# A change to a kernel

A Trainium2 kernel in raw Bass. Each change is traced through the code before it is run; then its result is given, and at the end why.

## The inputs

From the reference program:

~~~python
kernel_name = 'mk_seq_preln_d1_jaxref_r8_72e79f'
~~~

The reference program's inputs, by name, type and shape:

~~~text
L0_attn_x: float32 [2, 1024, 128]
L0_attn_W_attn: float32 [128, 384]
L0_attn_b_attn: float32 [384]
L0_attn_W_proj: float32 [128, 128]
L0_attn_b_proj: float32 [128]
L0_ffn_Wg: float32 [8, 128]
L0_ffn_W1: float32 [8, 512, 128]
L0_ffn_b1: float32 [8, 512]
L0_ffn_Wo: float32 [128, 256]
L0_ffn_bo: float32 [128]
~~~

## The kernel

This version passes the check below. Parts that the changes do not touch are left out, as marked.

~~~python
import concourse.bass as bass
from concourse import mybir
from contextlib import ExitStack
F32 = mybir.dt.float32
F32R = mybir.dt.float32r
U32 = mybir.dt.uint32
ALU = mybir.AluOpType
ACT = mybir.ActivationFunctionType
AX = mybir.AxisListType
P = 128
B, T, C = 2, 1024, 128
H, DH = 16, 8
WIN, POOLED, LEVELS = 64, 8, 4
NB = T // WIN
GH = 4
NG = H // GH
UNITS = B * NG
LK = LEVELS * POOLED
TT = T // P
SLOTS = 3
HR = GH * DH
VC = HR + GH
SR = SLOTS * HR
E, HID = 8, 256
TOPK = 2
LN_EPS, GATE_EPS = 1e-5, 1e-9
QSCALE = 1.0 / float(DH) ** 0.5
PAD = WIN
C_IDENT = 0
C_BAND = C_IDENT + P
C_POOLW = C_BAND + WIN
C_DEN = C_POOLW + 1
C_IOTA = C_DEN + GH
C_SPREAD = C_IOTA + E
C_HEAD = C_SPREAD + P
C_COLS = C_HEAD + GH
def shape_constants(np):
    c = np.zeros((P, C_COLS), np.float32)
    c[:, C_IDENT:C_IDENT + P] = np.eye(P)
    key, qry = np.arange(P)[:, None], np.arange(WIN)[None, :]
    c[:, C_BAND:C_BAND + WIN] = np.where((key > qry) & (key <= qry + WIN), np.finfo(np.float32).max, 0.0)
    weight = POOLED * 2.0 ** ((np.arange(P) % LK) // POOLED)
    c[:, C_POOLW] = weight
    for j in range(GH):
        c[j * LK:(j + 1) * LK, C_DEN + j] = weight[:LK]
    c[:, C_IOTA:C_IOTA + E] = np.arange(E)
    c[0:H, C_SPREAD:C_SPREAD + C] = np.arange(C)[None, :] // DH == np.arange(H)[:, None]
    for r in range(SR + 2 * GH):
        c[r, C_HEAD + r % GH] = 1.0
    return c
def weights_by_input(np, inputs):
    def paired(w, bias):
        rows = np.array(w, np.float32)
        rows[C - 1] = bias
        last = np.array(np.broadcast_to(w[C - 1], w.shape), np.float32)
        last[C - 1] = 0.0
        return rows, last
    def by_row(w):
        w = np.array(w, np.float32)
        for t in range(2):
            part = w[..., t * C:(t + 1) * C]
            part[...] = part.reshape(part.shape[:-1] + (NG, GH, DH)).swapaxes(-1, -2).reshape(part.shape).copy()
        return w
    wqkv, wqkv_last = paired(by_row(inputs["L0_attn_W_attn"]), by_row(inputs["L0_attn_b_attn"]))
    w1, w1_last = paired(np.asarray(inputs["L0_ffn_W1"]).transpose(2, 0, 1).reshape(C, E * 2 * HID), np.asarray(inputs["L0_ffn_b1"]).reshape(-1))
    wg, wg_last = paired(np.asarray(inputs["L0_ffn_Wg"]).T, 0.0)
    wo = np.asarray(inputs["L0_ffn_Wo"]).T.reshape(2, P, C).transpose(1, 0, 2)
    return {
        "x": inputs["L0_attn_x"], "wqkv": np.stack([wqkv, wqkv_last], 1), "w_proj": inputs["L0_attn_W_proj"], "b_proj": inputs["L0_attn_b_proj"],
        "wg": np.stack([wg, wg_last], 1), "w1": np.stack([w1.reshape(C, E, 2 * HID), w1_last.reshape(C, E, 2 * HID)], 2), "wo": wo,
        "b_o": inputs["L0_ffn_bo"], "shape_constants": shape_constants(np),
    }
GENERAL = {"xT", "qk", "kp", "v", "pv", "guard", "shiftT", "spread", "proj", "x2T", "gatelog", "hidT", "y"}
ACT_LAST = {"v", "hidT"}
ACT_FIRST = {"xT", "qk", "kp", "x2T"}
LAG = 3
GUARD_AT = [2, 0, 0, 5, 3, 1, 0]
HEADS_AT = {(u, (5 if u == NG - 1 else 6) + j): [(u + 2, j)] for u in range(UNITS - 2) if u + 2 != NG for j in range(GH)}
HEADS_AT.update({(NG - 1, 0): [(NG, 0), (NG, 1)], (NG - 1, 1): [(NG, 2), (NG, 3)]})
HEADS_BY_DVE = [("heads", 0, 2), ("heads", 0, 3)]
SPU = 2 + NB // 2
def schedule():
# ... lines 83 to 87 left out
    def mask():
        s.append(("mask",) + unmasked.pop(0))
    def attend():
        u, k = local.pop(0)
        s.append(("out", u, k))
        if k % 4 == 1:
            s.extend(norms)
            norms.clear()
        if k % 4 == 3:
            norms.append(("values", u, k // 4))
        if k == NB // 2 - 1:
            norms.append(("norm", u))
# ... lines 100 to 113 left out
    for u in range(UNITS):
# ... lines 115 to 133 left out
        if u % NG == NG - 1:
            mask()
            while local:
                if len(local) == 1 and u == NG - 1:
                    s.append(("pv", 1))
                attend()
            if u == UNITS - 1:
                s += norms + [("gate", 0, 3)]
            norms.clear()
    beside = {
        (0, 4): [("rden", 1)], (1, 4): [("spread", 1, 0), ("spread", 1, 1)], (3, 1): [("proj", 1, 0)],
        (3, 3): [("stat2", 1, 0)], (3, 5): [("proj", 1, 1)], (4, 2): [("stat2", 1, 1)], (4, 6): [("apply2", 1, 0)],
        (4, 7): [("apply2", 1, 1)], (5, 2): [("x2T", 1, 0)], (5, 4): [("x2T", 1, 1)], (6, 0): [("gatelog", 1, 0)],
# ... lines 147 to 149 left out
    for t in range(B * TT):
        for e in range(E):
            s.append(("hidden", t, e))
            s += beside.get((t, e), [])
            if t and e == 5:
                s.append(("hidT", t - 1))
            if t and e == 7:
                s.append(("y", t - 1))
    return s + [("hidT", B * TT - 1), ("y", B * TT - 1)]
SCHEDULE = schedule()
GEN = [s for s in SCHEDULE if s[0] in GENERAL]
GEN_AT = {s: n for n, s in enumerate(GEN)}
GEN_BANKS = 3
SCORE_BANKS = 3
HID_BANKS = 5
P_RING = 5
SIG_RING, TMP_RING = 3, 5
LAST_BY_PE = 2
LAST_EXPERTS = [(B * TT - 1, e) for e in range(E - LAST_BY_PE, E)]
STAGES = 3
LN_TILES = TT // 2
def build(nc, x_d, wqkv_d, wproj_d, bproj_d, wg_d, w1_d, wo_d, bo_d, const_d, out_d):
    ctx = ExitStack()
    with ctx:
        def sb(name, shape, dt=F32):
            return ctx.enter_context(nc.sbuf_tensor(name, shape, dt))
        def sem(name):
            return ctx.enter_context(nc.semaphore(name))
        const = sb("const", [P, C_COLS])
        ident = const[:, C_IDENT:C_IDENT + P]
        band = const[:, C_BAND:C_BAND + WIN]
        xres = sb("xres", [P, B * TT, C])
        xnorm = sb("xnorm", [P, B * TT, C])
        attT = sb("attT", [P, T])
        denom = sb("denom", [P, T])
        wqkv = attT[:, 0:6 * C].rearrange("p (n c) -> p n c", n=2)
        wqkv_hi = sb("wqkv_hi", [P, 3 * C], F32R)
        wqkv_lo = sb("wqkv_lo", [P, 3 * C], F32R)
        dcomp = sb("dcomp", [P, P])
# ... lines 189 to 194 left out
        pool_sum = [sb(f"pool_sum{l}", [P, T // (POOLED << l)]) for l in range(LEVELS)]
        xpool = sb("xpool", [P, NB, LEVELS, POOLED])
        xpool_hi = sb("xpool_hi", [P, NB, LK], F32R)
        xpool_lo = sb("xpool_lo", [P, NB, LK], F32R)
        arena = sb("arena", [P, 4, T], F32R)
        q_hi, q_lo, k_hi, k_lo = (arena[:, n, :] for n in range(4))
        kpool_hi = sb("kpool_hi", [P, NB * LK], F32R)
        kpool_lo = sb("kpool_lo", [P, NB * LK], F32R)
        vwin = sb("vwin", [P, NB, C])
        vpool = sb("vpool", [P, NB, NG, VC])
        qst = [sb(f"qst{i}", [P, T], F32R) for i in range(2)]
        qmk = [sb(f"qmk{i}", [P, GH, T], F32R) for i in range(2)]
# ... lines 207 to 209 left out
        vaug = [sb(f"vaug{i}", [P, NB // 2, GH, VC]) for i in range(2)]
        work = sb("work", [P, P_RING * 512 + 2 * NB * WIN])
        prob = [work[:, i * 512:(i + 1) * 512].rearrange("p (c j q) -> p c j q", c=2, j=GH) for i in range(P_RING)]
        probp = [work[:, P_RING * 512 + i * T:P_RING * 512 + (i + 1) * T].rearrange("p (c q) -> p c q", q=WIN) for i in range(2)]
# ... lines 214 to 223 left out
        w1_stage = [sb("w1_stage", [P, 2, 2 * HID]), sb("w1_stage2", [P, 2, 2 * HID]), xnorm[:, 0:TT, :].rearrange("p (n t) c -> p n (t c)", n=2)]
        w1T_hi = qmk[0][:, :, :].rearrange("p a (b n) -> p (a b) n", b=2)
        w1T_lo = arena[:, :, :].rearrange("p a (b n) -> p (a b) n", b=2)
        woT = sb("woT", [P, 2, C])
# ... lines 228 to 230 left out
        x2T = [(xT_hi, xT_lo), (kst[0], kst[1])]
        glog = sb("glog", [P, TT, E])
        gtop = sb("gtop", [P, TT, 8])
        gidx = sb("gidx", [P, TT, 8], U32)
        gidx_f = sb("gidx_f", [P, TT, TOPK])
        gexp = sb("gexp", [P, TT, E])
        gsel = sb("gsel", [P, 2, TT, E])
        gsum = sb("gsum", [P, 4, TT])
        comb = sb("comb", [P, B * TT, E])
        csum = sb("csum", [P, B * TT])
        ring = [work[:, i * HID:(i + 1) * HID] for i in range(SIG_RING + TMP_RING + 4)]
        sig, gtmp = ring[0:SIG_RING], ring[SIG_RING:SIG_RING + TMP_RING]
        gacc = ring[SIG_RING + TMP_RING:SIG_RING + TMP_RING + 2]
        hidT = [r.rearrange("p (a q) -> p a q", a=2) for r in ring[SIG_RING + TMP_RING + 2:]]
        ybias = sb("ybias", [P, C])
        yout = [sb(f"yout{i}", [P, C]) for i in range(2)]
        bank = [ctx.enter_context(nc.psum_tensor(f"bank{i}", [P, 512], F32)) for i in range(8)]
        def gen_bank(step):
            return bank[5 + GEN_AT[step] % GEN_BANKS]
        x_in = [sem(f"x_in{b}") for b in range(3)]
        const_in, wqkv_in, late_in = sem("const_in"), sem("wqkv_in"), sem("late_in")
        w1_in = [sem(f"w1_in{i}") for i in range(STAGES)]
        mask_done = sem("mask_done")
        xt_ready = sem("xt_ready")
        den_in, rden_ready, rden_in = sem("den_in"), sem("rden_ready"), sem("rden_in")
        zero_ready = sem("zero_ready")
        ones_ready = sem("ones_ready")
        heads_ready = sem("heads_ready")
        wqkv_ready = sem("wqkv_ready")
        gen_full = sem("gen_full")
        gen_hi = sem("gen_hi")
        gen_dve = sem("gen_dve")
        gen_act = sem("gen_act")
        veps_ready, rstd_ready, nmr_ready = sem("veps_ready"), sem("rstd_ready"), sem("nmr_ready")
        xn_ready, ln2_ready = sem("xn_ready"), sem("ln2_ready")
        xb_ready = sem("xb_ready")
        pool_ready = sem("pool_ready")
        shift_ready = sem("shift_ready")
        qst_in = [sem(f"qst_in{i}") for i in range(2)]
        kst_in = [sem(f"kst_in{i}") for i in range(2)]
        qmk_in = [sem(f"qmk_in{i}") for i in range(2)]
        pv_act = sem("pv_act")
        pkm_ready = sem("pkm_ready")
        shift_in = [sem(f"shift_in{i}") for i in range(2)]
        pks_in = sem("pks_in")
        score_full, exp_done, out_done, norm_done, vaug_ready = (sem(n) for n in ("score_full", "exp_done", "out_done", "norm_done", "vaug_ready"))
        w1_whole, w1_high, w1_ready = sem("w1_whole"), sem("w1_high"), sem("w1_ready")
        wg_ready = sem("wg_ready")
        gsub_ready, gexp_ready = sem("gsub_ready"), sem("gexp_ready")
        hid_full, sig_done, hid_done, acc_done = (sem(n) for n in ("hid_full", "sig_done", "hid_done", "acc_done"))
        out_sent = [sem(f"out_sent{i}") for i in range(2)]
        dve_step, pool_step = sem("dve_step"), sem("pool_step")
        def wait_gen_done(eng, step):
            kind = step[0] in ACT_LAST
            n = sum((s[0] in ACT_LAST) == kind for s in GEN[:GEN_AT[step] + 1])
            eng.wait_ge(gen_act if kind else gen_dve, n)
        def wait_gen_full(eng, step):
            eng.wait_ge(gen_full, GEN_AT[step] + 1)
        def wait_gen_hi(eng, step):
            eng.wait_ge(gen_hi, sum(s[0] in ACT_FIRST for s in GEN[:GEN_AT[step] + 1]))
        def wait_unit_loads(eng, u, *sems):
            for pair, n in sems:
                eng.wait_ge(pair[u % 2], 16 * n * (u // 2 + 1))
        def pv_part(eng, bk, ci, j):
            src = slice(ci * LK, (ci + 1) * LK)
            out = vpool[j * LK:(j + 1) * LK, ci:NB:4, :, j * DH:(j + 1) * DH]
            val = bk[src, :].rearrange("p (c g x) -> p c g x", c=4, g=NG)[:, :, :, j * DH:(j + 1) * DH]
            weight = const[src, C_POOLW:C_POOLW + 1]
            if ci >= 2:
                return eng.activation(out, val, ACT.Copy, scale=weight)
            return eng.tensor_scalar(out, val, weight, None, ALU.mult)
        def head_columns(eng, u, j):
            eng.wait_ge(pks_in, 48 * (u + 1))
            if u >= 2:
                eng.wait_ge(score_full, (u - 2) * SPU + 2)
            out = pkm[u % 2][0:SR, :, j, :]
            src = pks[:, :].bitcast(F32).rearrange("p (c k) -> p c k", k=LK)
            mine = const[0:SR, C_HEAD + j:C_HEAD + j + 1]
            if ("heads", u, j) in HEADS_BY_DVE:
                eng.tensor_scalar(out, src, mine, None, ALU.mult).then_inc(pkm_ready, 1)
            else:
                eng.activation(out, src, ACT.Copy, scale=mine).then_inc(pkm_ready, 1)
        PV_PARTS = [(ci, j) for ci in range(2) for j in range(GH)]
        QST, KST, QMK, SHIFT = (qst_in, 3), (kst_in, 3), (qmk_in, 4), (shift_in, 2)
        block = ctx.enter_context(nc.Block())
        @block.sync
        def _(sp):
            xv = x_d.rearrange("b (t p) c -> b p t c", p=P)
            sp.dma_start(xres[:, 0:TT // 2, :], xv[0, :, 0:TT // 2, :]).then_inc(x_in[0], 16)
            sp.dma_start(xres[:, TT // 2:TT, :], xv[0, :, TT // 2:TT, :]).then_inc(x_in[1], 16)
            sp.dma_start(const[:, :], const_d).then_inc(const_in, 16)
            sp.dma_start(xres[:, TT:2 * TT, :], xv[1]).then_inc(x_in[2], 16)
            sp.dma_start(wproj[:, :], wproj_d).then_inc(late_in, 16)
# ... lines 324 to 327 left out
            def move(dst, src):
                return sp.dma_start(dst.bitcast(F32), src.bitcast(F32))
            def load_w1(n):
                sp.dma_start(w1_stage[n % STAGES][:, :, :], w1_d[:, n]).then_inc(w1_in[n % STAGES], 16)
            def load_queries(u):
                b, g, s = u // NG, u % NG, u % 2
                rows = slice(g * HR, (g + 1) * HR)
                wait_gen_done(sp, ("qk", b, 0, 1))
                if u >= 2:
                    sp.wait_ge(score_full, (u - 2) * SPU + 2)
                    wait_unit_loads(sp, u - 2, QMK)
                for n, src in enumerate((q_hi, q_hi, q_lo)):
                    move(qst[s][n * HR:(n + 1) * HR, :], src[rows, :]).then_inc(qst_in[s], 16)
            def load_pooled(u):
                b, g, s = u // NG, u % NG, u % 2
                rows = slice(g * HR, (g + 1) * HR)
                if u:
                    sp.wait_ge(pkm_ready, GH * u)
                wait_gen_done(sp, ("kp", b))
                for n, src in enumerate((kpool_hi, kpool_lo, kpool_hi)):
                    move(pks[n * HR:(n + 1) * HR, :], src[rows, :]).then_inc(pks_in, 16)
            def load_stacks(u):
                load_queries(u)
                load_pooled(u)
            def load_keys(u):
                g, s = u % NG, u % 2
                rows = slice(g * HR, (g + 1) * HR)
                wait_gen_done(sp, ("qk", u // NG, 1, 1))
                if u >= 2:
                    sp.wait_ge(score_full, (u - 1) * SPU)
                for n, src in enumerate((k_hi, k_lo, k_hi)):
                    move(kst[s][n * HR:(n + 1) * HR, PAD:], src[rows, :]).then_inc(kst_in[s], 16)
            def load_head_queries(u):
                s = u % 2
                wait_unit_loads(sp, u, QST)
                if u < 2:
                    sp.wait_ge(zero_ready, 2 * u + 2)
                for j in range(GH):
                    move(qmk[s][j:SR:GH, j, :], qst[s][j:SR:GH, :]).then_inc(qmk_in[s], 16)
            def load_local(u):
                load_keys(u)
                load_head_queries(u)
            def load_shift(u):
                s = u % 2
                wait_gen_done(sp, ("shiftT", u))
                move(qmk[s][SR:SR + 2, :, :], nshiftT[:, :]).then_inc(shift_in[s], 16)
                move(qst[s][SR:SR + 2 * GH, :], nshiftT[:, :]).then_inc(shift_in[s], 16)
            def load_denominators(b):
                sp.wait_ge(norm_done, NG * (b + 1))
                for g in range(NG):
                    sp.dma_start(dcomp[g * HR:(g + 1) * HR, :], denom[g * HR:g * HR + GH, :]).then_inc(den_in, 16)
            def load_reciprocals(b):
                sp.wait_ge(rden_ready, b + 1)
                sp.dma_start(rden, dcomp[:, :]).then_inc(rden_in, 16)
# ... lines 382 to 420 left out
        def _(gp):
            steps = [0]
            def then(ins):
                steps[0] += 1
                ins.then_inc(pool_step, 1)
                gp.wait_ge(pool_step, steps[0])
            then(gp.memset(nhalf[:, :], -0.5))
            def rstd_of(n):
                cols = slice(LN_TILES * (n % 2), LN_TILES * (n % 2 + 1))
                gp.wait_ge(veps_ready, n + 1)
                gp.tensor_tensor(rstd[:, cols], veps[:, cols], nhalf[:, cols], ALU.pow).then_inc(rstd_ready, 1)
                if n >= 2 * B:
                    gp.wait_ge(rstd_ready, n + 1)
                    then(gp.tensor_tensor(nmr[:, cols], mv[:, cols, 0], rstd[:, cols], ALU.mult))
                    gp.tensor_scalar(nmr[:, cols], nmr[:, cols], -1.0, None, ALU.mult).then_inc(nmr_ready, 1)
            def add_bproj(b):
                gp.wait_ge(xn_ready, 2 * (b + 1))
                gp.wait_ge(late_in, 80)
                gp.tensor_tensor(xres[:, b * TT:(b + 1) * TT, :], xres[:, b * TT:(b + 1) * TT, :],
                                 bproj_b[:, :].unsqueeze(1).broadcast_to([P, TT, C]), ALU.add).then_inc(xb_ready, 1)
            def values_of(hu):
                u, h = hu // 2, hu % 2
                b, g = u // NG, u % NG
# ... lines 444 to 446 left out
                if hu >= 2:
                    gp.wait_ge(out_done, 4 * (hu - 1))
                half = NB // 2
                for j in range(GH):
# ... lines 451 to 453 left out
            def blank_keys(i):
                then(gp.memset(kst[i][:, 0:PAD].bitcast(F32), 0.0))
                gp.memset(kst[i][SR:SR + 2, :].bitcast(F32), 1.0).then_inc(zero_ready, 1)
                gp.wait_ge(zero_ready, 2 * i + 1)
            def blank_queries(i):
                gp.memset(qmk[i][:, :, :].bitcast(F32), 0.0).then_inc(zero_ready, 1)
                gp.wait_ge(zero_ready, 2 * i + 2)
            gp.memset(xnorm[:, :, C - 1:C], 1.0).then_inc(ones_ready, 1)
# ... lines 462 to 478 left out
            def whole_w1(n):
                st = w1_stage[n % STAGES]
                gp.wait_ge(w1_in[n % STAGES], 16 * (n // STAGES + 1))
                gp.tensor_tensor(st[:, 0, :], st[:, 0, :], st[:, 1, :], ALU.subtract).then_inc(w1_whole, 1)
# ... lines 483 to 506 left out
        def _(act):
# ... lines 508 to 514 left out
            for step in SCHEDULE:
# ... lines 516 to 536 left out
                elif kind == "v":
                    _, b, n = step
                    wait_gen_full(act, step)
                    if b:
                        act.wait_ge(vaug_ready, UNITS)
                    full = gen_bank(step)[:, :].rearrange("p (w c) -> p w c", w=4)
                    act.activation(vwin[:, 8 * n + 1:8 * n + 8:2, :], full, ACT.Copy)
                    act.activation(vwin[WIN:P, 8 * n:8 * n + 7:2, :], full[0:WIN], ACT.Copy)
                    k = 4 if n == 0 else 3
                    act.activation(vwin[0:WIN, 8 * n + 2:8 * n + 2 * k + 1:2, :], full[WIN:P, 0:k, :], ACT.Copy).then_inc(gen_act, 1)
                elif kind == "w1":
                    n = step[1]
# ... lines 549 to 572 left out
                elif kind == "score":
                    _, u, i = step
                    act.wait_ge(score_full, sc + 1)
                    if i < 2:
                        if u >= 2:
                            act.wait_ge(out_done, 8 * (u - 1))
                        act.activation(probp[u % 2][:, 8 * i:8 * (i + 1), :],
                                       bank[sc % SCORE_BANKS][:, :].rearrange("p (c q) -> p c q", q=WIN), ACT.Exp).then_inc(exp_done, 1)
                    else:
                        if lo >= P_RING:
                            act.wait_ge(out_done, lo - P_RING + 1)
                        act.activation(prob[lo % P_RING][:, :, :, :],
                                       bank[sc % SCORE_BANKS][:, :].rearrange("p (c j q) -> p c j q", c=2, j=GH), ACT.Exp).then_inc(exp_done, 1)
                        lo += 1
                    sc += 1
                elif kind == "norm":
# ... lines 589 to 594 left out
                    for e in range(2):
                        blocks = ob[:, :].rearrange("p (k q) -> p k q", q=WIN)
                        act.activation(by_parity[0][g * HR:(g + 1) * HR, :, e, :], blocks[64 * e:64 * e + HR], ACT.Copy)
                        ins = act.activation(by_parity[1][g * HR:g * HR + GH, :, e, :], blocks[64 * e + HR:64 * e + VC], ACT.Copy)
                    ins.then_inc(norm_done, 1)
                elif kind == "gate" and step[2] == 0:
                    act.wait_ge(gsub_ready, step[1] + 1)
                    act.activation(gexp[:, :, :], gexp[:, :, :], ACT.Exp).then_inc(gexp_ready, 1)
                elif kind == "hidden":
                    act.wait_ge(hid_full, hn + 1)
                    if hn == 0:
                        act.wait_ge(out_done, 8 * UNITS)
                    if hn >= SIG_RING:
                        act.wait_ge(hid_done, hn - SIG_RING + 1)
                    act.activation(sig[hn % SIG_RING][:, :], bank[hn % HID_BANKS][:, HID:2 * HID], ACT.Sigmoid).then_inc(sig_done, 1)
                    hn += 1
                elif kind == "hidT":
# ... lines 612 to 618 left out
        def _(dve):
            steps = [0]
            def then(ins):
                steps[0] += 1
                ins.then_inc(dve_step, 1)
                dve.wait_ge(dve_step, steps[0])
            def statistics(tiles):
                done = lns[0] - 1
                if done > 0:
                    dve.wait_ge(xn_ready, min(done, 2 * B))
                if done > 2 * B:
                    dve.wait_ge(ln2_ready, done - 2 * B)
                o = LN_TILES * (lns[0] % 2)
                for i, t in enumerate(tiles):
# ... lines 633 to 639 left out
            def normalise(tiles):
                o = LN_TILES * (lns[1] % 2)
                lns[1] += 1
                dve.wait_ge(rstd_ready, lns[1])
                for i, t in enumerate(tiles):
                    ins = dve.tensor_scalar(xnorm[:, t, 0:C - 1], xres[:, t, 0:C - 1], mv[:, o + i, 0:1], rstd[:, o + i:o + i + 1], ALU.subtract, ALU.mult)
                return ins
            def tiles_of(b, n):
                return range(b * TT + 4 * n, b * TT + 4 * n + 4)
            lns = [0, 0]
            def weights():
                dve.wait_ge(wqkv_in, 16)
                then(dve.tensor_tensor(wqkv[:, 0, :], wqkv[:, 0, :], wqkv[:, 1, :], ALU.subtract))
                then(dve.tensor_copy(wqkv_hi[:, :], wqkv[:, 0, :]))
                dve.tensor_tensor(wqkv_lo[:, :], wqkv[:, 0, :], wqkv_hi[:, :].bitcast(F32), ALU.subtract).then_inc(wqkv_ready, 1)
            def weight_columns():
                then(dve.tensor_copy(vpool[:, :, :, HR:VC].rearrange("p c g d -> p (c g) d"),
                                     const[:, C_DEN:C_DEN + GH].unsqueeze(1).broadcast_to([P, NB * NG, GH])))
            def gate(b, part):
                tiles = slice(b * TT, (b + 1) * TT)
                if part == 0:
                    wait_gen_done(dve, ("gatelog", b, 3))
                    for t in range(TT):
                        ins = dve.max(gtop[:, t, :], glog[:, t, :])
                    then(ins)
                    dve.tensor_tensor(gexp[:, :, :], glog[:, :, :], gtop[:, :, 0:1].broadcast_to([P, TT, E]), ALU.subtract).then_inc(gsub_ready, 1)
                if part == 1:
                    for t in range(TT):
                        ins = dve.max_index(gidx[:, t, :], gtop[:, t, :], glog[:, t, :])
                    then(ins)
                    then(dve.tensor_copy(gidx_f[:, :, :], gidx[:, :, 0:TOPK]))
                    for k in range(TOPK):
                        ins = dve.tensor_tensor(gsel[:, k, :, :], gidx_f[:, :, k:k + 1].broadcast_to([P, TT, E]),
                                                const[:, C_IOTA:C_IOTA + E].unsqueeze(1).broadcast_to([P, TT, E]), ALU.is_equal)
                    then(ins)
                if part == 2:
                    dve.wait_ge(gexp_ready, b + 1)
                    then(dve.tensor_reduce(gsum[:, 0, :], gexp[:, :, :], AX.X, ALU.add))
                    then(dve.reciprocal(gsum[:, 1, :], gsum[:, 0, :]))
                    dve.tensor_tensor(gexp[:, :, :], gexp[:, :, :], gsum[:, 1, :].unsqueeze(2).broadcast_to([P, TT, E]), ALU.mult)
                    then(dve.tensor_tensor(gsel[:, 0, :, :], gsel[:, 0, :, :], gsel[:, 1, :, :], ALU.add))
                    then(dve.tensor_tensor(gexp[:, :, :], gexp[:, :, :], gsel[:, 0, :, :], ALU.mult))
                if part == 3:
                    then(dve.tensor_reduce(gsum[:, 2, :], gexp[:, :, :], AX.X, ALU.add))
                    then(dve.tensor_scalar(gsum[:, 2, :], gsum[:, 2, :], GATE_EPS, None, ALU.add))
                    then(dve.reciprocal(gsum[:, 3, :], gsum[:, 2, :]))
                    then(dve.tensor_tensor(comb[:, tiles, :], gexp[:, :, :], gsum[:, 3, :].unsqueeze(2).broadcast_to([P, TT, E]), ALU.mult))
                    then(dve.tensor_reduce(csum[:, tiles], comb[:, tiles, :], AX.X, ALU.add))
            dve.memset(xT_hi[:, 0:PAD].bitcast(F32), 0.0)
            dve.memset(xT_lo[:, 0:PAD].bitcast(F32), 0.0)
            dve.memset(vpool[:, :, :, 0:HR].rearrange("p c g d -> p (c g) d"), 0.0)
            then(dve.memset(xpool[:, :, :, :], 0.0))
            hn = lo = 0
            for step in SCHEDULE:
                kind = step[0]
                if kind in GENERAL and kind not in ACT_LAST:
                    bk = gen_bank(step)
                    (wait_gen_hi if kind in ACT_FIRST else wait_gen_full)(dve, step)
                if kind == "weights":
                    weights()
                elif kind == "weight columns":
                    weight_columns()
                elif kind == "stat":
                    _, b, n = step
                    dve.wait_ge(x_in[n if b == 0 else 2], 16)
                    statistics(tiles_of(b, n))
                elif kind == "apply":
                    normalise(tiles_of(*step[1:])).then_inc(xn_ready, 1)
                elif kind == "xT":
                    _, b, n = step
                    if b:
# ... lines 711 to 715 left out
                elif kind == "pool":
                    wait_gen_done(dve, ("xT", step[1], 1))
                    for l in range(1, LEVELS):
                        pair = pool_sum[l - 1][:, :].rearrange("p (a two) -> p a two", two=2)
# ... lines 720 to 738 left out
                elif kind == "pv":
# ... lines 740 to 745 left out
                    pv_part(dve, bk, *PV_PARTS[-1]).then_inc(gen_dve, 1)
                elif kind == "guard":
                    _, u, m = step
                    if u and m == 0:
                        dve.wait_ge(shift_ready, u)
                    sc = bk[:, :].rearrange("p (i c j l k) -> p i c j l k", i=2, c=2, l=LEVELS, k=POOLED)
# ... lines 752 to 754 left out
                    mx = lmax[:, 2 * m:2 * m + 2, :, 0]
                    dve.tensor_reduce(mx[0:WIN, :, :], sc[0:WIN, :, 0, :, 0, :], AX.X, ALU.max)
                    dve.tensor_reduce(mx[WIN:P, :, :], sc[WIN:P, :, 1, :, 0, :], AX.X, ALU.max).then_inc(gen_dve, 1)
                elif kind == "shift":
                    u = step[1]
                    wait_gen_done(dve, ("guard", u, 3))
                    if u:
                        wait_gen_full(dve, ("shiftT", u - 1))
                    then(dve.tensor_reduce(nshift[:, :, :].rearrange("p j i -> p i j"), lmax[:, :, :, :], AX.X, ALU.min, negate=True))
                    then(dve.tensor_copy(nshift_parts[:, 0, :, :], nshift[:, :, :]))
                    dve.tensor_tensor(nshift_parts[:, 1, :, :], nshift[:, :, :], nshift_parts[:, 0, :, :].bitcast(F32), ALU.subtract)\
                       .then_inc(shift_ready, 1)
                elif kind == "shiftT":
                    u = step[1]
                    if u:
                        wait_unit_loads(dve, u - 1, SHIFT)
                    dve.tensor_copy(nshiftT[:, :], bk[0:2 * GH * TT, 0:P]).then_inc(gen_dve, 1)
                elif step in HEADS_BY_DVE:
                    head_columns(dve, *step[1:])
                elif kind == "mask":
                    _, u, k = step
                    dve.wait_ge(exp_done, u * SPU + 2 + k + 1)
                    dve.tensor_tensor(prob[lo % P_RING][:, :, :, :].rearrange("p c j q -> p (c j) q"),
                                      prob[lo % P_RING][:, :, :, :].rearrange("p c j q -> p (c j) q"),
                                      band.unsqueeze(1).broadcast_to([P, 2 * GH, WIN]), ALU.min).then_inc(mask_done, 1)
                    lo += 1
                elif kind == "rden":
                    dve.wait_ge(den_in, 16 * NG * (step[1] + 1))
                    dve.reciprocal(dcomp[:, :], dcomp[:, :]).then_inc(rden_ready, 1)
                elif kind == "spread":
                    _, b, h = step
                    cols = slice(512 * h, 512 * (h + 1))
                    dve.wait_ge(norm_done, NG * (b + 1))
                    dve.tensor_tensor(attT[:, cols], attT[:, cols], bk[:, :], ALU.mult).then_inc(gen_dve, 1)
                elif kind == "proj":
                    _, b, n = step
                    tiles = slice(b * TT + 4 * n, b * TT + 4 * n + 4)
                    dve.wait_ge(xb_ready, b + 1)
                    dve.tensor_tensor(xres[:, tiles, :], xres[:, tiles, :], bk[:, :].rearrange("p (t c) -> p t c", t=4), ALU.add)\
                       .then_inc(gen_dve, 1)
# ... lines 795 to 798 left out
                elif kind == "w1":
                    n = step[1]
                    if n == 0:
                        wait_unit_loads(dve, UNITS - 1, QST, KST)
                        wait_unit_loads(dve, UNITS - 2, QST, KST)
                    dve.wait_ge(w1_high, n + 1)
                    dve.tensor_tensor(w1T_lo[:, n, :], w1_stage[n % STAGES][:, 0, :], w1T_hi[:, n, :].bitcast(F32), ALU.subtract).then_inc(w1_ready, 1)
# ... lines 806 to 819 left out
                elif kind == "hidden":
                    _, t, e = step
                    dve.wait_ge(sig_done, hn + 1)
                    if e == 0:
                        if t >= 2:
                            wait_gen_full(dve, ("hidT", t - 2))
                        dst = gacc[t % 2]
                    else:
                        m = t * (E - 1) + e - 1
                        if m >= TMP_RING:
                            dve.wait_ge(acc_done, m - TMP_RING + 1)
                        dst = gtmp[m % TMP_RING]
                    dve.scalar_tensor_tensor(dst[:, :], bank[hn % HID_BANKS][:, 0:HID], comb[:, t, e:e + 1], sig[hn % SIG_RING][:, :],
                                             ALU.mult, ALU.mult).then_inc(hid_done, 1)
                    hn += 1
                elif kind == "y":
                    t = step[1]
                    if t >= 2:
                        dve.wait_ge(out_sent[t % 2], 16 * (t // 2))
                    if t:
                        wait_gen_done(dve, ("y", t - 1))
                    then(dve.scalar_tensor_tensor(ybias[:, :], bo_b[:, :], csum[:, t:t + 1], xres[:, t, :], ALU.mult, ALU.add))
                    dve.tensor_tensor(yout[t % 2][:, :], ybias[:, :], bk[:, 0:C], ALU.add).then_inc(gen_dve, 1)
        @block.tensor
        def _(pe):
            def split3(out, lhs, rhs, start=True, stop=True):
                pe.matmul(out, lhs[0], rhs[0], start=start, stop=False)
                pe.matmul(out, lhs[0], rhs[1], start=False, stop=False)
                return pe.matmul(out, lhs[1], rhs[0], start=False, stop=stop)
            wq, wk, wv = (tuple(w[:, t * C:(t + 1) * C] for w in (wqkv_hi, wqkv_lo)) for t in range(3))
            sc = lo = hn = 0
            for step in SCHEDULE:
                kind = step[0]
                if kind in GENERAL:
                    bk = gen_bank(step)
                    n = GEN_AT[step]
                    if n >= GEN_BANKS:
                        wait_gen_done(pe, GEN[n - GEN_BANKS])
                if kind == "xT":
                    _, b, n = step
                    pe.wait_ge(xn_ready, 2 * b + n + 1)
                    if b == n == 0:
                        pe.wait_ge(const_in, 16)
                        pe.wait_ge(ones_ready, 1)
                    for i in range(4):
                        ins = pe.transpose(bk[:, i * P:(i + 1) * P], xnorm[:, b * TT + 4 * n + i, :], ident)
                elif kind == "qk":
                    _, b, t, n = step
                    pe.wait_ge(wqkv_ready, 1)
                    pe.wait_ge(xt_ready, 2 * b + n + 1)
                    cols = slice(PAD + 512 * n, PAD + 512 * (n + 1))
                    ins = split3(bk[:, :], (wq, wk)[t], (xT_hi[:, cols], xT_lo[:, cols]))
                elif kind == "kp":
                    pe.wait_ge(pool_ready, step[1] + 1)
                    ins = split3(bk[:, :], wk, tuple(x[:, :, :].rearrange("p c k -> p (c k)") for x in (xpool_hi, xpool_lo)))
# ... lines 875 to 901 left out
                elif kind == "proj":
                    _, b, n = step
                    wait_gen_done(pe, ("spread", b, n))
                    pe.wait_ge(late_in, 80)
                    for i in range(4):
# ... lines 907 to 920 left out
                elif kind == "hidT":
# ... lines 922 to 926 left out
                    else:
                        pe.wait_ge(hid_done, E * B * TT)
                        rest = [gtmp[(t * (E - 1) + e - 1) % TMP_RING] for _, e in LAST_EXPERTS]
                        for i in range(2):
                            for k, src in enumerate(rest):
                                ins = pe.matmul(bk[:, i * P:(i + 1) * P], src[:, i * P:(i + 1) * P], ident, start=(i == k == 0), stop=False)
                        pe.wait_ge(acc_done, (E - 1) * (t + 1) - LAST_BY_PE)
                        for i in range(2):
                            ins = pe.matmul(bk[:, i * P:(i + 1) * P], gacc[t % 2][:, i * P:(i + 1) * P], ident, start=False, stop=(i == 1))
                elif kind == "y":
                    t = step[1]
# ... lines 938 to 942 left out
                elif kind == "score":
                    _, u, i = step
                    s = u % 2
                    out = bank[sc % SCORE_BANKS]
                    if sc >= SCORE_BANKS:
                        pe.wait_ge(exp_done, sc - SCORE_BANKS + 1)
                    if i == 0:
                        pe.wait_ge(heads_ready, min(u, 1) + 1)
                        wait_unit_loads(pe, u, SHIFT)
                    if i < 2:
                        for k in range(8):
                            c = 8 * i + k
                            ins = pe.matmul(out[:, k * WIN:(k + 1) * WIN], pkm[s][0:SR + 2 * GH, c, :, :].rearrange("p j k -> p (j k)"),
                                            qst[s][0:SR + 2 * GH, c * WIN:(c + 1) * WIN], start=True, stop=True)
                    else:
                        if i == 2:
                            wait_unit_loads(pe, u, KST, QMK)
                        for k in range(2):
                            c = 2 * (i - 2) + k
                            ins = pe.matmul(out[:, k * 256:(k + 1) * 256], kst[s][0:SR + 2, c * WIN:c * WIN + P],
                                            qmk[s][0:SR + 2, :, c * WIN:(c + 1) * WIN], start=True, stop=True)
                    ins.then_inc(score_full, 1)
                    sc += 1
                elif kind == "out":
                    _, u, k = step
                    hu = 2 * u + k // 4
                    ob = bank[3 + u % 2]
                    pe.wait_ge(mask_done, lo + 1)
                    if k % 4 == 0:
                        pe.wait_ge(vaug_ready, hu + 1)
                    if k == 0 and u >= 2:
                        pe.wait_ge(norm_done, u - 1)
                    if k == 0 and u % NG == 0:
                        wait_gen_done(pe, ("pv", u // NG))
                    o = [ob[64 * e:64 * e + VC, k * WIN:(k + 1) * WIN] for e in range(2)]
                    for j in range(GH):
                        for e in range(2):
                            pe.matmul(o[e], vaug[hu % 2][:, (2 * k + e) % 8, j, :], prob[lo % P_RING][:, e, j, :], start=(j == 0), stop=False)
                    for e in range(2):
                        c = 2 * k + e
                        ins = pe.matmul(o[e], vpool[:, c, u % NG, :], probp[u % 2][:, c, :], start=False, stop=True)
                    ins.then_inc(out_done, 1)
                    lo += 1
                elif kind == "hidden":
                    _, t, e = step
                    b = t // TT
                    if hn >= HID_BANKS:
                        pe.wait_ge(hid_done, hn - HID_BANKS + 1)
                    elif hn == 0:
                        pe.wait_ge(exp_done, UNITS * SPU)
                    elif hn == SCORE_BANKS:
                        pe.wait_ge(norm_done, UNITS)
                    if hn == 0:
                        pe.wait_ge(w1_ready, E)
                    if e == 0 and t % TT == 0:
                        wait_gen_done(pe, ("x2T", b, 1))
                    rows = slice(PAD + (t % TT) * P, PAD + (t % TT + 1) * P)
                    ins = split3(bank[hn % HID_BANKS][:, :], tuple(x[:, rows] for x in x2T[b]), (w1T_hi[:, e, :], w1T_lo[:, e, :]))
                    ins.then_inc(hid_full, 1)
                    hn += 1
                if kind in GENERAL:
                    ins.then_inc(gen_full, 1)
def kernel(**inputs):
    import numpy as np
    import concourse.bacc as bacc
    from concourse.bass_utils import run_bass_kernel_spmd
    nc = bacc.Bacc("TRN2", target_bir_lowering=False, num_devices=1)
    arrays, args = {}, []
    for name, a in weights_by_input(np, inputs).items():
        arrays[name] = np.ascontiguousarray(a)
        args.append(nc.dram_tensor(name, arrays[name].shape, mybir.dt.from_np(arrays[name].dtype), kind="ExternalInput").ap())
    args.append(nc.dram_tensor("out", (B, T, C), F32, kind="ExternalOutput").ap())
# ... lines 1015 to 1018 left out
~~~

## The check

Each version is built for the chip and then run in the instruction-level simulator with its race detector on. The run must end, and the outputs must be finite and agree with the reference within bounds. A version can fail by a data race, a semaphore race, a deadlock, NaN or inf, wrong values, a read of memory that it has not written, or a refusal by the build. The simulator fills memory that was never written with NaN and refuses most reads of bytes that still belong to an earlier tile. The race detector takes semaphore waits and drains, with what follows from them, as order. Queue order serves between TensorE's matmuls and transposes, except in the row-tile case below; on another engine it does not order a compute instruction's write after an earlier compute instruction's read, whatever the distance. It also counts as data races, when nothing orders them, two engines on one PSUM bank and 32-partition quadrant, reads included; two matmuls from different row tiles of one tiling mode into one bank and quadrant; and two Pool instructions in which different Q7 cores both read or both write the same 16 partitions, the cores being counted from each operand's start partition. A wait on an engine's compute instruction covers its earlier compute instructions. Most reads of SBUF or PSUM bytes last written under another tensor's name are refused, padding included.

## Change 1, to the kernel above

~~~diff
--- before.py
+++ after.py
@@ -33,12 +33,14 @@
 C_IOTA = C_DEN + GH
 C_SPREAD = C_IOTA + E
 C_HEAD = C_SPREAD + P
-C_COLS = C_HEAD + GH
+C_BARRED = C_HEAD + GH
+C_COLS = C_BARRED + WIN
 def shape_constants(np):
     c = np.zeros((P, C_COLS), np.float32)
     c[:, C_IDENT:C_IDENT + P] = np.eye(P)
     key, qry = np.arange(P)[:, None], np.arange(WIN)[None, :]
     c[:, C_BAND:C_BAND + WIN] = np.where((key > qry) & (key <= qry + WIN), np.finfo(np.float32).max, 0.0)
+    c[:, C_BARRED:C_BARRED + WIN] = np.where((key > qry) & (key <= qry + WIN), 0.0, -2.0 ** 127)
     weight = POOLED * 2.0 ** ((np.arange(P) % LK) // POOLED)
     c[:, C_POOLW] = weight
     for j in range(GH):
@@ -167,6 +169,12 @@
 LAST_BY_PE = 2
 LAST_EXPERTS = [(B * TT - 1, e) for e in range(E - LAST_BY_PE, E)]
 STAGES = 3
+MASK_BY_PE = (1, 3, 5, 7)
+STILL = {("xT", 0, 0): 14, ("xT", 0, 1): 10, ("kp", 0): 8, ("guard", 0, 0): 10, ("shiftT", 0): 4, ("score", 0, 0): 6}
+STILL.update({("shiftT", u): 4 for u in range(1, UNITS)})
+STILL.update({("guard", u, 0): 2 for u in range(1, UNITS)})
+STILL.update({("score", u, 0): 2 for u in range(1, UNITS)})
+STILL.update({("spread", b, 0): 4 for b in range(B)})
 LN_TILES = TT // 2
 def build(nc, x_d, wqkv_d, wproj_d, bproj_d, wg_d, w1_d, wo_d, bo_d, const_d, out_d):
     ctx = ExitStack()
@@ -243,6 +251,9 @@
         gacc = ring[SIG_RING + TMP_RING:SIG_RING + TMP_RING + 2]
         hidT = [r.rearrange("p (a q) -> p a q", a=2) for r in ring[SIG_RING + TMP_RING + 2:]]
         ybias = sb("ybias", [P, C])
+        still = sb("still", [P, 512], F32R)
+        ident_r = sb("ident_r", [P, P], F32R)
+        bar = sb("bar", [P, WIN], F32R)[:, :]
         yout = [sb(f"yout{i}", [P, C]) for i in range(2)]
         bank = [ctx.enter_context(nc.psum_tensor(f"bank{i}", [P, 512], F32)) for i in range(8)]
         def gen_bank(step):
@@ -251,6 +262,7 @@
         const_in, wqkv_in, late_in = sem("const_in"), sem("wqkv_in"), sem("late_in")
         w1_in = [sem(f"w1_in{i}") for i in range(STAGES)]
         mask_done = sem("mask_done")
+        still_ready, bar_ready = sem("still_ready"), sem("bar_ready")
         xt_ready = sem("xt_ready")
         den_in, rden_ready, rden_in = sem("den_in"), sem("rden_ready"), sem("rden_in")
         zero_ready = sem("zero_ready")
@@ -284,6 +296,13 @@
             kind = step[0] in ACT_LAST
             n = sum((s[0] in ACT_LAST) == kind for s in GEN[:GEN_AT[step] + 1])
             eng.wait_ge(gen_act if kind else gen_dve, n)
+        def barred_by_pe(lo):
+            return lo % (NB // 2) in MASK_BY_PE
+        def wait_prob(eng, lo):
+            if barred_by_pe(lo):
+                eng.wait_ge(exp_done, lo // (NB // 2) * SPU + 2 + lo % (NB // 2) + 1)
+            else:
+                eng.wait_ge(mask_done, sum(not barred_by_pe(k) for k in range(lo + 1)))
         def wait_gen_full(eng, step):
             eng.wait_ge(gen_full, GEN_AT[step] + 1)
         def wait_gen_hi(eng, step):
@@ -653,6 +672,8 @@
                 then(dve.tensor_copy(wqkv_hi[:, :], wqkv[:, 0, :]))
                 dve.tensor_tensor(wqkv_lo[:, :], wqkv[:, 0, :], wqkv_hi[:, :].bitcast(F32), ALU.subtract).then_inc(wqkv_ready, 1)
             def weight_columns():
+                dve.tensor_copy(ident_r[:, :], ident)
+                dve.tensor_copy(bar, const[:, C_BARRED:C_BARRED + WIN]).then_inc(bar_ready, 1)
                 then(dve.tensor_copy(vpool[:, :, :, HR:VC].rearrange("p c g d -> p (c g) d"),
                                      const[:, C_DEN:C_DEN + GH].unsqueeze(1).broadcast_to([P, NB * NG, GH])))
             def gate(b, part):
@@ -685,6 +706,7 @@
                     then(dve.reciprocal(gsum[:, 3, :], gsum[:, 2, :]))
                     then(dve.tensor_tensor(comb[:, tiles, :], gexp[:, :, :], gsum[:, 3, :].unsqueeze(2).broadcast_to([P, TT, E]), ALU.mult))
                     then(dve.tensor_reduce(csum[:, tiles], comb[:, tiles, :], AX.X, ALU.add))
+            dve.memset(still[:, :].bitcast(F32), 0.0).then_inc(still_ready, 1)
             dve.memset(xT_hi[:, 0:PAD].bitcast(F32), 0.0)
             dve.memset(xT_lo[:, 0:PAD].bitcast(F32), 0.0)
             dve.memset(vpool[:, :, :, 0:HR].rearrange("p c g d -> p (c g) d"), 0.0)
@@ -773,10 +795,10 @@
                     head_columns(dve, *step[1:])
                 elif kind == "mask":
                     _, u, k = step
-                    dve.wait_ge(exp_done, u * SPU + 2 + k + 1)
-                    dve.tensor_tensor(prob[lo % P_RING][:, :, :, :].rearrange("p c j q -> p (c j) q"),
-                                      prob[lo % P_RING][:, :, :, :].rearrange("p c j q -> p (c j) q"),
-                                      band.unsqueeze(1).broadcast_to([P, 2 * GH, WIN]), ALU.min).then_inc(mask_done, 1)
+                    if not barred_by_pe(lo):
+                        dve.wait_ge(exp_done, u * SPU + 2 + k + 1)
+                        tile = prob[lo % P_RING][:, :, :, :].rearrange("p c j q -> p (c j) q")
+                        dve.tensor_tensor(tile, tile, band.unsqueeze(1).broadcast_to([P, 2 * GH, WIN]), ALU.min).then_inc(mask_done, 1)
                     lo += 1
                 elif kind == "rden":
                     dve.wait_ge(den_in, 16 * NG * (step[1] + 1))
@@ -847,9 +869,18 @@
                 pe.matmul(out, lhs[0], rhs[1], start=False, stop=False)
                 return pe.matmul(out, lhs[1], rhs[0], start=False, stop=stop)
             wq, wk, wv = (tuple(w[:, t * C:(t + 1) * C] for w in (wqkv_hi, wqkv_lo)) for t in range(3))
+            def keep_streaming(times, done):
+                u = min(done // (NB // 2), UNITS - 1)
+                if u >= 2:
+                    pe.wait_ge(norm_done, u - 1)
+                for _ in range(times):
+                    pe.matmul(bank[3 + u % 2][:, :], still[:, 0:P], still[:, :], start=(done % (NB // 2) == 0), stop=False, skip_group_check=True)
+            pe.wait_ge(still_ready, 1)
             sc = lo = hn = 0
             for step in SCHEDULE:
                 kind = step[0]
+                if step in STILL:
+                    keep_streaming(STILL[step], lo)
                 if kind in GENERAL:
                     bk = gen_bank(step)
                     n = GEN_AT[step]
@@ -957,17 +988,22 @@
                     else:
                         if i == 2:
                             wait_unit_loads(pe, u, KST, QMK)
+                        barred = barred_by_pe(i - 2)
+                        if barred:
+                            if u == 0:
+                                pe.wait_ge(bar_ready, 1)
+                            pe.matmul(out[:, :], ident_r[:, :], bar.unsqueeze(1).broadcast_to([P, 2 * GH, WIN]), start=True, stop=False)
                         for k in range(2):
                             c = 2 * (i - 2) + k
                             ins = pe.matmul(out[:, k * 256:(k + 1) * 256], kst[s][0:SR + 2, c * WIN:c * WIN + P],
-                                            qmk[s][0:SR + 2, :, c * WIN:(c + 1) * WIN], start=True, stop=True)
+                                            qmk[s][0:SR + 2, :, c * WIN:(c + 1) * WIN], start=not barred, stop=(k == 1 or not barred))
                     ins.then_inc(score_full, 1)
                     sc += 1
                 elif kind == "out":
                     _, u, k = step
                     hu = 2 * u + k // 4
                     ob = bank[3 + u % 2]
-                    pe.wait_ge(mask_done, lo + 1)
+                    wait_prob(pe, lo)
                     if k % 4 == 0:
                         pe.wait_ge(vaug_ready, hu + 1)
                     if k == 0 and u >= 2:
~~~

### Trace

1. The diff in order.
 - Constants: `C_BARRED` adds 64 columns to `const`, 0 in the band and -2^127 outside it.
 - `MASK_BY_PE` and `STILL`: which local tiles TensorE bars, and before which steps filler matmuls run.
 - New SBUF: `still` [128,512], `ident_r` [128,128], `bar` [128,64], all F32R. New semaphores `still_ready` and `bar_ready`.
 - `barred_by_pe` and `wait_prob`: choose `exp_done` or `mask_done`.
 - `weight_columns`: two DVE copies. Prologue: a DVE memset of `still`.
 - DVE mask step: skipped for barred tiles.
 - PE `keep_streaming`: filler into `bank[3 + u % 2]`, all 512 columns.
 - PE score: an identity matmul first for barred tiles, then accumulation. PE out: `wait_prob`.

2. Who writes the new operands? `still` is memset through an F32 view of the same tensor, increments `still_ready` to 1, and PE waits for 1 before its loop. `ident_r` is written before `bar` on DVE; `bar` increments `bar_ready`, and a wait on an engine's compute instruction covers its earlier compute instructions. PE waits for it at u = 0, i = 3, the first barred tile (i-2 = 1), and later units follow in PE order. The copies read `const`, whose DVE-side load wait may be in lines left out. They stand directly before a copy that reads the same `const` tensor, so the order they need is the order that copy needs, with no work between. Growth is 256+2048+512+256 = 3072 bytes per partition; the total cannot be formed.

3. Are the barred scores right? `ident_r` as lhsT times `bar` gives bar at each [key, query], repeated over 8 groups of 64, so 512 columns, one bank. `start=True` clears and sets the bits; k = 0 writes columns 0..255 and k = 1 writes 256..511 with `start=False`, so both add. Out of band: about -1.7e38 plus a finite score, whose Exp is 0. In band: 0 plus the score. All operands are F32R in SBUF. The values agree with min against the band of 0.

4. Do the counts agree? SPU = 2+8 = 10. lo = 0: not barred, `mask_done` >= 1. lo = 1: `exp_done` >= 0+2+1+1 = 4, which is scores 0, 1 and locals 0, 1. lo = 2: `mask_done` >= 2. lo = 9: `exp_done` >= 10+2+1+1 = 14. lo = 63: 70+2+7+1 = 80, the last. lo = 62: unbarred among 0..62 are 32, and DVE gives 4 per unit, 32 in all. DVE advances `lo` on skipped steps too, so its `prob` slot stays aligned. ACT reuses a `prob` slot behind `out_done` >= lo-5+1, which still follows the consumer. No loss of order is found here.

5. Filler inside attention: which bank, and does a reader overlap? For done = 0..7, u = 0 and bank 3; for 8..15, bank 4; for 16..23, bank 3 again behind `norm_done` >= 1, so unit 0 has been evacuated. The norm of unit u-1 reads the other bank. PE writes to one bank from one row tile, as here, are in order. No two-engine conflict arises while done < 64.

6. Is a zero accumulation harmless to finished columns? Suppose out k = 0 and k = 1 are issued. The first matmul of k = 1 has `start=(j == 0)`, True, and the Trainium skill's PSUM page says that this clears the bits over the whole 2 KiB bank on the quadrants written, leaving data. Columns 0..63 then hold unit results with clear bits. A filler with `start=False` over 512 columns overwrites where the bit is clear, so it puts 0 into columns 0..63. This destroys results whenever done % 8 is 2 or more at a STILL step. At done % 8 = 1 the bits of columns 0..63 are still set and adding 0 is harmless. The value of `lo` at each guard, shiftT and score step depends on schedule lines left out, so this wrong-values fault is possible, not proven.

7. Filler after attention: `STILL.update({("spread", b, 0): 4 for b in range(B)})` includes ("spread", 1, 0). The `beside` table puts it at (1, 4), after hidden step (t=1, e=4). All 64 outs are issued, so PE `lo` = 64. Then `u = min(64 // 8, 7)` = 7, bank index 3+1 = 4, and `start=(64 % 8 == 0)` is True. Four matmuls write all of bank 4.

8. Who owns bank 4 then? `HID_BANKS = 5` makes banks 0..4 the hidden ring. Hidden (1,1) is hn = 9, in bank 9 % 5 = 4. Hidden (1,4) is hn = 12, in bank 2. The next user of bank 4 is hn = 14, which waits `hid_done` >= 10. At the filler, the newest printed wait is that of hn = 12: `hid_done` >= 12-5+1 = 8, covering hn 0..7 only. The filler's own wait is `norm_done` >= 6, already met. The generic `wait_gen_done` of the spread comes after `keep_streaming`, and spread's other waits too.

9. Could something else order hn = 9's readers? ACT reads `bank[4][:, HID:2*HID]` for Sigmoid, and DVE reads `bank[4][:, 0:HID]`. Their completion reaches PE through `hid_done` >= 10, not waited for before the filler. `hidT` 0 comes at (1,5) and `y` 0 at (1,7), both later. Printed `beside` entries between (1,1) and (1,4) hold no PE step; three lines are left out, though the printed keys ascend from (0,4) to (6,0). So PE writes zeros over all 128 partitions of bank 4 with nothing ordering the ACT and DVE reads of hn = 9: a write against a read and also a bank × quadrant conflict. If the filler lands first, the hidden value is zero as well.

10. Does the norm of unit 7 add another? It reads bank 4, but hn = 3 waited `norm_done` >= 8, so that read is closed.

11. Weighing: the bank 4 conflict at ("spread", 1, 0) follows from printed lines and numbers, and needs no particular timing for a detector that goes by waits. The overwriting of finished columns would show only when outputs are compared, and rests on unseen schedule positions. No cycle or unmet count was found. The forecast is a data race on bank 4.

Verdict before the run: it fails with a data race (chance of passing: 6 in 100).

### Result

The version produced NaN or inf.

~~~text
NonfiniteError: dcomp has 8192 nonfinite elements, 50%
~~~

## Trying a fix

Step 6 found it: 8192 of `dcomp`'s 128 x 128 elements are nonfinite, as reciprocals of zeroed denominators. A filler at `done % 8` = 5 wipes four of eight column groups: likely the 50%. Fill unfinished columns only; steps 7 to 9's bank 4 race needs a free hidden bank.

~~~diff
--- before.py
+++ after.py
@@ -874,6 +874,11 @@
                 if u >= 2:
                     pe.wait_ge(norm_done, u - 1)
+                dst = bank[3 + u % 2]
+                if done == UNITS * (NB // 2):
+                    pe.wait_ge(hid_done, hn - HID_BANKS + 1)
+                    dst = bank[hn % HID_BANKS]
+                first = done % (NB // 2) * WIN
                 for _ in range(times):
-                    pe.matmul(bank[3 + u % 2][:, :], still[:, 0:P], still[:, :], start=(done % (NB // 2) == 0), stop=False, skip_group_check=True)
+                    pe.matmul(dst[:, first:512], still[:, 0:P], still[:, first:512], start=(first == 0), stop=False, skip_group_check=True)
             pe.wait_ge(still_ready, 1)
             sc = lo = hn = 0
~~~

Filler now starts at column 64 times `done % 8`, so finished outputs survive and each later out starts afresh. At ("spread", 1, 0), hn = 13 selects bank 3 and waits `hid_done` >= 9, exactly what the next hidden step needs, so its readers are closed. The earlier wait could only add a cycle through left-out steps; none appears in the printed order. Barred values, never yet compared, remain the main risk. Chance of passing: 83 in 100.

The patched version passed the check.

The patched version was not run on a chip. The patch cures the wiped columns. It gives up width: a filler after m finished steps streams 512 - 64m columns. At ("spread", 1, 0) it also waits for `hid_done` >= 9 before its four matmuls. Those lines were never tested alone, so the bank 4 race stays a reading of the code. Phase 5 was a guess at left-out schedule lines.

## Why change 1 failed

The deciding rule is the one that step 6 took from the Trainium skill's PSUM page: `first_mm` clears written-bits over the whole bank in the written quadrants, and a later matmul without it overwrites where the bit is clear. Before the change only `out` steps wrote banks 3 and 4 during attention, each in its own 64 columns, so cleared bits elsewhere did no harm. A chip would be harmed too: the skill gives this behaviour as measured on trn2.

The trace in hindsight. Step 6 found the mechanism, then left it as "possible, not proven", and step 11 ranked it below the bank 4 race. The trace never followed the zeros onward: no step visited `dve.reciprocal(dcomp[:, :], dcomp[:, :])`, so step 11's claim that the damage "would show only when outputs are compared" is false, and its forecast named the wrong failure. The code showed it: `norm` copies the sum rows to `by_parity[1]`, whose definition is left out, on the row numbers at which `load_denominators` reads `denom`, and `("rden", 1)` stands at (0, 4), before `("spread", 1, 0)` at (1, 4), so even batch 1's reciprocal precedes the bank 4 race. `STILL` also names guard, shiftT and score steps for every unit, and `LAG = 3` suggests phase 5, so harmless phases 0 and 1 throughout were implausible.

The count in steps 7 to 9 holds: hn = 9 is in bank 4 and hn = 12 waits only for `hid_done` >= 8. That race is likely real but later, and no run shows it. The patched version does not have it, since that filler goes to bank 3 behind the wait that hn = 13 makes anyway.

To carry over. When a matmul with `start=False` writes a PSUM bank and quadrants in which other column groups use `start=True`, track which columns still have their bits set: it adds there and overwrites the others, even when it carries only zeros. Follow a zeroed denominator to its reciprocal before naming the failure.
